# A change to a kernel

A Trainium2 kernel in raw Bass. Each change is traced through the code before it is run; then its result is given, and at the end why.

## The inputs

From the reference program:

~~~python
kernel_name = 'mk_seq_postln_d2_jaxref_r8_896d1f'
~~~

The reference program's inputs, by name, type and shape:

~~~text
L0_attn_x: float32 [32, 256, 128]
L0_attn_w_qkv: float32 [128, 384]
L0_attn_b_qkv: float32 [384]
L0_attn_a_q: float32 [8, 16]
L0_attn_b_q: float32 [16, 8]
L0_attn_a_v: float32 [8, 16]
L0_attn_b_v: float32 [16, 8]
L0_attn_w_proj: float32 [128, 128]
L0_attn_b_proj: float32 [128]
L0_ffn_gate_w: float32 [8, 128]
L0_ffn_w1: float32 [8, 128, 128]
L0_ffn_b1: float32 [8, 128]
L0_ffn_w2: float32 [8, 128, 128]
L0_ffn_b2: float32 [8, 128]
L1_attn_w_qkv: float32 [128, 384]
L1_attn_w_proj: float32 [128, 128]
L1_ffn_signatures_raw: float32 [64, 128]
L1_ffn_knot_values: float32 [8]
L1_ffn_temperature: float32 [1]
L1_ffn_compress_w1: float32 [128, 32]
L1_ffn_compress_b1: float32 [32]
L1_ffn_compress_w2: float32 [32, 2]
L1_ffn_compress_b2: float32 [2]
L1_ffn_spline_w1: float32 [64, 2, 16]
L1_ffn_spline_b1: float32 [64, 16]
L1_ffn_spline_w2: float32 [64, 16, 1]
L1_ffn_spline_b2: float32 [64, 1]
L1_ffn_directions: float32 [64, 128]
L1_ffn_norm_gamma: float32 [128]
L1_ffn_norm_beta: float32 [128]
L1_ffn_output_scale: float32 [1]
~~~

## The kernel

This version passes the check below. Parts that the changes do not touch are left out, as marked.

~~~python
from contextlib import ExitStack
import concourse.bass as bass
import numpy as np
from concourse import mybir
F32 = mybir.dt.float32
BF16 = mybir.dt.bfloat16
I32 = mybir.dt.int32
ALU = mybir.AluOpType
ACT = mybir.ActivationFunctionType
AX_X = mybir.AxisListType.X
P = 128
B, N, C = 32, 256, 128
H, D = 16, 8
# ... lines 14 to 19 left out
PARTS = 3
KROWS = PARTS * PARTS * D
MROWS = 2
# ... lines 23 to 25 left out
SLOTS = 3
# ... lines 27 to 36 left out
DEPTH = 5
# ... lines 38 to 43 left out
    def has(self, lag):
        return self.loop or 0 <= self.off - lag < self.total
    def seq(self, lag, k=1, c=0):
        return self.i * (self.slots * k) + (k * (self.off - lag) + c)
    def slot(self, lag):
        return (self.off - lag) % self.slots
    def turn(self, lag, k=16, c=0):
        return self.i * k + (k * ((self.off - lag) // self.slots + 1) + c)
def apart(eng, mem):
    eng.sem_inc(mem["apart"], 1)
def wait(eng, sem, value):
    if not isinstance(value, int) or value > 0:
        eng.wait_ge(sem, value)
def pipeline(eng, step, slots=SLOTS, depth=DEPTH, total=B, ahead=1):
    first = depth
    loops = (total - ahead - first) // slots
    for s in range(first):
        step(Step(0, s, slots, total))
    with eng.Fori(0, loops) as i:
        for r in range(slots):
            step(Step(i, first + r, slots, total))
    for s in range(first + slots * loops, total + depth - 1):
        step(Step(0, s, slots, total))
def attention(nc, name, mem, causal, x_dram, lora, rope):
    at = AT[name]
    x_all, wqk, wv, wo, bqk, bv, bo = (mem[k] for k in ("x_all", "wqk", "wv", "wo", "bqk", "bv", "bo"))
    ident, ident_h, mask_qk, mask_kq = (mem[k] for k in ("ident", "ident_h", "mask_qk", "mask_kq"))
# ... lines 71 to 73 left out
    with ExitStack() as ctx:
        def sb(label, shape, dt=F32):
            return ctx.enter_context(nc.sbuf_tensor(f"{name}_{label}", shape, dt))
        def sem(label):
            return nc.alloc_semaphore(name=f"{name}_{label}")
        scratch = nc.dram_tensor(f"{name}_scratch", (SLOTS, K_BLOCK + 2 * PARTS - 1, P, N), BF16, kind="Internal").ap()
        x_in, q_st, k_st, v_sb = (mem[k] for k in ("x_in", "q_st", "k_st", "v_sb"))
        xT = sb("xT", [P, SLOTS, N])
# ... lines 82 to 113 left out
        xT_ready, qk_ready, v_ready, rows_ready, mT_ready, cols_ready, pv_ready, o_ready, onT_ready, y_ready = (
            sem(x) for x in ("xT_ready", "qk_ready", "v_ready", "rows_ready", "mT_ready", "cols_ready", "pv_ready",
                             "o_ready", "onT_ready", "y_ready"))
        xT_kept, qk_kept, v_kept, max_kept, mhi_kept, mparts_kept, mT_kept, probs_kept, oT_kept = (
            sem(x) for x in ("xT_kept", "qk_kept", "v_kept", "max_kept", "mhi_kept", "mparts_kept", "mT_kept",
# ... lines 119 to 135 left out
        def _(sp):
            def load_x(st, lag):
                wait(sp, xT_ready, st.seq(lag, c=1 - SLOTS))
# ... lines 139 to 141 left out
            def step(st):
# ... lines 143 to 148 left out
                if st.has(1):
# ... lines 150 to 152 left out
                    wait(sp, cols_ready, st.seq(SLOTS + 1, H, H))
                    for j in range(PARTS):
                        rows = slice(PARTS * D * j, PARTS * D * (j + 1))
# ... lines 156 to 159 left out
                if st.has(2) and x_dram is not None:
                    sp.dma_start(x_all[:, bass.ds(st.seq(2, TB), TB), :],
                                 x_dram[:, bass.ds(st.seq(2, TB), TB), :]).then_inc(x_old_loaded[st.slot(2)], 16)
# ... lines 163 to 166 left out
                if st.has(0):
# ... lines 168 to 170 left out
                    wait(sp, q_stacked[sl], st.turn(SLOTS, 16 * STACKS))
                    apart(sp, mem)
                    wait(sp, k_stacked[sl], st.turn(SLOTS, 16 * STACKS))
# ... lines 174 to 181 left out
        def _(pool):
            def step(st):
                if st.has(4) and x_dram is not None:
                    wait(pool, y_kept, st.seq(4))
# ... lines 186 to 235 left out
        def _(act):
            def step(st):
                for n in range(H):
                    if st.has(3):
                        u, j = n // 4, n % 4
                        act.wait_ge(cols_ready, st.seq(3, H, n + 1))
                        if j == 0:
                            wait(act, pv_ready, st.seq(3, 4, u + 1 - PROBS))
                        nc.scalar.activation(probs_of(st, 3, u)[:, j, 0:W], col_ps[:, n % 2, 0:W], ACT.Exp,
                                             scale=scale).then_inc(probs_kept, 1)
                    if n == at["act_xT"] and st.has(0):
                        act.wait_ge(xT_ready, st.seq(0, c=1))
                        wait(act, v_ready, st.seq(SLOTS, c=1))
                        nc.scalar.copy(xT[:, st.slot(0), :], in_ps[:, 0:N]).then_inc(xT_kept, 1)
# ... lines 250 to 255 left out
                    for s in range(2):
                        if n == at["act_qk"][s] and st.has(0):
                            if s == 0:
                                act.wait_ge(qk_ready, st.seq(0, c=1))
                                wait(act, rest_kept, st.seq(0))
# ... lines 261 to 264 left out
                            if lora:
                                nc.scalar.activation(qk[:, s, :], in_ps[:, s * N:(s + 1) * N], ACT.Identity,
                                                     bias=bqk[:, s:s + 1]).then_inc(qk_kept, 1)
                            else:
                                nc.scalar.copy(qk[:, s, :], in_ps[:, s * N:(s + 1) * N]).then_inc(qk_kept, 1)
                    for g in range(2):
                        if n == at["act_oT"][g] and st.has(4):
                            act.wait_ge(pv_ready, st.seq(4, 4, 4))
                            wait(act, o_ready, st.seq(4))
                            nc.scalar.copy(oT_sb[:, g * N:(g + 1) * N], out_ps[:, g * N:(g + 1) * N])\
                                .then_inc(oT_kept, 1)
                    if n == at["act_onT"] and st.has(4):
                        act.wait_ge(onT_ready, st.seq(4, c=1))
                        wait(act, y_ready, st.seq(4))
                        nc.scalar.copy(onT_sb[:, :], fin_ps[:, 0:N]).then_inc(onT_kept, 1)
# ... lines 280 to 287 left out
        def _(dve):
            def row_max(st, u):
                p, t = u // TB, u % TB
                if u % NH == 0:
                    wait(dve, mparts_kept, st.seq(2, 2, u // NH - 1))
# ... lines 293 to 298 left out
            def split_max(st, g):
                dve.wait_ge(max_kept, st.seq(2, UNITS, UNITS // 2 * (g + 1)))
                wait(dve, mT_ready, st.seq(3, 2, g + 1))
# ... lines 302 to 306 left out
            def keep_v(st):
                dve.wait_ge(v_ready, st.seq(2, c=1))
                wait(dve, pv_ready, st.seq(2 + SLOTS, 4, 4))
# ... lines 310 to 317 left out
            def normalise_o(st):
                dve.wait_ge(o_ready, st.seq(4, c=1))
                wait(dve, onT_ready, st.seq(4))
# ... lines 321 to 329 left out
            def add_residual(st):
# ... lines 331 to 336 left out
                if name in LN_ON_POOL:
                    wait(dve, ln_kept, st.seq(4, TB))
# ... lines 339 to 376 left out
        def _(pe):
            def transpose_x(st):
# ... lines 379 to 385 left out
                last.then_inc(xT_ready, 1)
# ... lines 387 to 399 left out
            def project_qk(st):
                pe.wait_ge(xT_kept, st.seq(0, c=1))
# ... lines 402 to 436 left out
            def score_rows(st, u):
# ... lines 438 to 442 left out
                wait(pe, max_kept, st.seq(2, UNITS, u + 1 - ROW_BANKS))
# ... lines 444 to 455 left out
            def score_cols(st, n):
# ... lines 457 to 461 left out
                wait(pe, probs_kept, st.seq(3, H, n - 1))
                bank = col_ps[:, n % 2, :]
                rows = KROWS + MROWS
# ... lines 465 to 474 left out
            def sum_values(st, lag, u):
                g, a = u // 2, u % 2
                if u == 0:
                    wait(pe, oT_kept, st.seq(lag, 2))
                    pe.wait_ge(v_kept, st.seq(lag, TB, TB))
                pe.wait_ge(probs_kept, st.seq(lag, H, 4 * u + 4))
                for t in range(TB):
                    first = t * P if causal else 0
                    for j in range(4):
                        h = head(4 * u + j)
                        last = nc.tensor.matmul(out_ps[32 * j:32 * j + 32, g * N + first:(g + 1) * N],
# ... lines 486 to 488 left out
                                                skip_group_check=True)
# ... lines 490 to 521 left out
GT = 8
# ... lines 523 to 527 left out
def moe(nc, mem, w):
    x_all, x_mid, ident = mem["x_all"], mem["x_mid"], mem["ident"]
    with ExitStack() as ctx:
        def sb(label, shape, dt=F32):
            return ctx.enter_context(nc.sbuf_tensor(f"moe_{label}", shape, dt))
        def sem(label):
            return nc.alloc_semaphore(name=f"moe_{label}")
# ... lines 535 to 539 left out
        xT = sb("xT", [P, 2, GT * P])
# ... lines 541 to 574 left out
        xT_ready, xT_kept, gates_ready, gates_kept, logits_ready, logits_kept = (
            sem(x) for x in ("xT_ready", "xT_kept", "gates_ready", "gates_kept", "logits_ready", "logits_kept"))
# ... lines 577 to 583 left out
        exT_ready, exT_kept, h_ready, pre_kept, h_kept, hT_ready, hT_kept, y_ready = (
            sem(x) for x in ("exT_ready", "exT_kept", "h_ready", "pre_kept", "h_kept", "hT_ready", "hT_kept",
# ... lines 586 to 588 left out
        def measure(dve, st, group, counted):
            tiles, j = bass.ds(group * GT, GT), st.slot(0)
# ... lines 591 to 598 left out
            nc.vector.tensor_copy(mean[:, tiles], mv[:, j, :, 0]).then_inc(mean_kept, 1)
            nc.vector.tensor_scalar(var[:, tiles], mv[:, j, :, 1], EPS, None, ALU.add).then_inc(var_kept, 1)
        with nc.Block() as block:
            @block.sync
            def _(sp):
                def step(st):
                    if st.has(0):
                        j = st.slot(0)
                        wait(sp, xT_ready, st.seq(1))
# ... lines 608 to 611 left out
            def _(pool):
# ... lines 613 to 617 left out
                def step(st):
                    if st.has(0):
                        pool.wait_ge(var_kept, st.seq(0, c=1))
                        tiles = bass.ds(st.seq(0, GT), GT)
# ... lines 622 to 630 left out
            def _(pe):
                def step(st):
                    if st.has(0):
                        j = st.slot(0)
                        pe.wait_ge(xs_loaded[j], st.turn(0))
                        wait(pe, xT_kept, st.seq(1, 2))
# ... lines 637 to 639 left out
                        last.then_inc(xT_ready, 1)
                    if st.has(1):
# ... lines 642 to 644 left out
                        pe.wait_ge(xT_kept, st.seq(1, 2, 2))
                        wait(pe, gates_kept, st.seq(2))
                        for g in range(4):
                            last = nc.tensor.matmul(g_ps[32 * g:32 * g + 32, j, 0:2 * P], gate_T[:, :],
                                                    xT[:, j, 2 * g * P:(2 * g + 2) * P], start=True, stop=True,
                                                    skip_group_check=True)
                        last.then_inc(gates_ready, 1)
                    if st.has(2):
                        j = st.slot(2)
                        pe.wait_ge(gates_kept, st.seq(2, c=1))
                        wait(pe, logits_kept, st.seq(3))
# ... lines 656 to 664 left out
            def _(act):
# ... lines 666 to 668 left out
                def step(st):
                    if st.has(0):
                        j = st.slot(0)
                        act.wait_ge(xT_ready, st.seq(0, c=1))
                        wait(act, gates_ready, st.seq(1))
                        for b in range(2):
                            nc.scalar.copy(xT[:, j, b * 512:(b + 1) * 512], t_ps[:, j, b, :]).then_inc(xT_kept, 1)
                    if st.has(1):
                        j = st.slot(1)
                        act.wait_ge(gates_ready, st.seq(1, c=1))
                        wait(act, logits_ready, st.seq(2))
                        nc.scalar.copy(gates_sb[:, j, :], g_ps[:, j, 0:2 * P]).then_inc(gates_kept, 1)
# ... lines 681 to 684 left out
                with act.Fori(0, LN_SPLIT) as i:
                    for t in range(GT):
                        tile = bass.ds(i * GT + t, 1)
                        nc.scalar.activation(x_mid[:, tile, :].rearrange("p t c -> p (t c)"),
                                             x_all[:, tile, :].rearrange("p t c -> p (t c)"), ACT.Identity,
                                             bias=shift[:, tile], scale=rstd[:, tile]).then_inc(ln_kept, 1)
            @block.vector
            def _(dve):
# ... lines 693 to 744 left out
                with dve.Fori(LN_SPLIT, GROUPS) as i:
                    for t in range(GT):
                        tile = bass.ds(i * GT + t, 1)
# ... lines 748 to 752 left out
        with nc.Block() as block:
            @block.sync
            def _(sp):
                with sp.If(sp.value_load(flag[0:1, 0:1], min_val=0, max_val=1) > 0):
                    for n, k in enumerate(("1", "2")):
# ... lines 758 to 760 left out
                        sp.dma_start(e_b[:, n, :, :].rearrange("p e c -> p (e c)"),
                                     bass.AP(b.tensor, b.offset, [[0, P], [1, E * C]])).then_inc(e_loaded, 16)
                    with sp.Fori(0, TILES // MT) as g:
                        sp.wait_ge(experts_done, g + FREE)
                        sp.dma_start(e_x[:, :, :], x_all[:, bass.ds(g * MT, MT), :]).then_inc(e_x_loaded, 16)
# ... lines 766 to 769 left out
            def _(pe):
                with pe.If(pe.value_load(flag[0:1, 0:1], min_val=0, max_val=1) > 0):
                    for s in (h_ready, hT_ready, y_ready):
                        pe.sem_inc(s, FREE)
                    pe.wait_ge(e_loaded, 64)
                    for n in range(2):
                        for half in range(2):
# ... lines 777 to 779 left out
                            for q in range(E // 2):
                                last = nc.tensor.transpose(t_ps[:, 0, k % 2, q * P:(q + 1) * P],
                                                           e_w[:, n, half * E // 2 + q, :], ident[:, :])
                            last.then_inc(ewT_ready, 1)
                    pe.wait_ge(ewT_kept, 4)
                    with pe.Fori(0, TILES // MT) as g:
                        pe.wait_ge(e_x_loaded, g * 16 + 16)
                        pe.wait_ge(exT_kept, g + FREE)
                        for t in range(MT):
                            last = nc.tensor.transpose(t_ps[:, 0, 0, t * P:(t + 1) * P], e_x[:, t, :], ident[:, :])
                        last.then_inc(exT_ready, 1)
                        pe.wait_ge(exT_kept, g + (1 + FREE))
                        apart(pe, mem)
                        with pe.Fori(0, E) as e:
                            pe.wait_ge(pre_kept, g * E + e + FREE)
                            for t in range(MT):
                                last = nc.tensor.matmul(t_ps[:, 0, 1, t * P:(t + 1) * P], e_xT[:, t * P:(t + 1) * P],
                                                        e_wT[:, 0, bass.ds(e, 1), :].rearrange("p e c -> p (e c)"),
                                                        start=True, stop=True)
                            last.then_inc(h_ready, 1)
                            pe.wait_ge(h_kept, g * E + (e + (1 + FREE)))
                            pe.wait_ge(hT_kept, g * E + e + FREE)
                            for t in range(MT):
                                last = nc.tensor.transpose(t_ps[:, 1, 0, t * P:(t + 1) * P], e_h[:, t, :],
                                                           ident[:, :])
# ... lines 805 to 807 left out
                            for t in range(MT):
                                last = nc.tensor.matmul(t_ps[:, 1, 1, t * P:(t + 1) * P], e_hT[:, t * P:(t + 1) * P],
                                                        e_wT[:, 1, bass.ds(e, 1), :].rearrange("p e c -> p (e c)"),
# ... lines 811 to 825 left out
            def _(act):
                with act.If(act.value_load(flag[0:1, 0:1], min_val=0, max_val=1) > 0):
                    for s in (exT_kept, h_kept, hT_kept):
                        act.sem_inc(s, FREE)
                    for k in range(4):
                        act.wait_ge(ewT_ready, k + 1)
                        nc.scalar.copy(e_wT[:, k // 2, k % 2 * 4:k % 2 * 4 + 4, :].rearrange("p e c -> p (e c)"),
                                       t_ps[:, 0, k % 2, :]).then_inc(ewT_kept, 1)
                    with act.Fori(0, TILES // MT) as g:
                        act.wait_ge(exT_ready, g + 1)
                        act.wait_ge(h_ready, g * E + FREE)
                        nc.scalar.copy(e_xT[:, :], t_ps[:, 0, 0, :]).then_inc(exT_kept, 1)
                        with act.Fori(0, E) as e:
                            act.wait_ge(pre_kept, g * E + (e + (1 + FREE)))
                            act.wait_ge(hT_ready, g * E + e + FREE)
                            nc.scalar.activation(e_h[:, :, :], e_pre[:, :, :], ACT.Silu).then_inc(h_kept, 1)
                            act.wait_ge(hT_ready, g * E + (e + (1 + FREE)))
                            act.wait_ge(y_ready, g * E + e + FREE)
                            nc.scalar.copy(e_hT[:, :], t_ps[:, 1, 0, :]).then_inc(hT_kept, 1)
# ... lines 845 to 848 left out
            def _(dve):
                with dve.If(dve.value_load(flag[0:1, 0:1], min_val=0, max_val=1) > 0):
# ... lines 851 to 860 left out
                    with dve.Fori(0, TILES // MT) as g:
# ... lines 862 to 864 left out
                        apart(dve, mem)
                        with dve.Fori(0, E) as e:
                            dve.wait_ge(h_ready, g * E + (e + (1 + FREE)))
                            dve.wait_ge(h_kept, g * E + e + FREE)
                            nc.vector.tensor_tensor(
                                e_pre[:, :, :], t_ps[:, 0, 1, :].rearrange("p (t c) -> p t c", c=C),
                                e_b[:, 0, bass.ds(e, 1), :].broadcast_to([P, MT, C]), ALU.add).then_inc(pre_kept, 1)
                            dve.wait_ge(y_ready, g * E + (e + (1 + FREE)))
                            nc.vector.tensor_tensor(
                                e_y[:, :, :], t_ps[:, 1, 1, :].rearrange("p (t c) -> p t c", c=C),
                                e_b[:, 1, bass.ds(e, 1), :].broadcast_to([P, MT, C]), ALU.add).then_inc(y_kept, 1)
                            dve.wait_ge(y_kept, g * E + (e + (1 + FREE)))
                            for t in range(MT):
                                nc.vector.scalar_tensor_tensor(
                                    out=e_acc[:, t, :], in0=e_y[:, t, :],
                                    scalar=weight[:, bass.ds(g * MT + t, 1), bass.ds(e, 1)].rearrange(
# ... lines 881 to 884 left out
                        nc.vector.tensor_tensor(x_all[:, bass.ds(g * MT, MT), :], x_all[:, bass.ds(g * MT, MT), :],
# ... lines 886 to 891 left out
                    with dve.Fori(0, TILES) as t:
                        tile = bass.ds(t, 1)
# ... lines 894 to 900 left out
NT = 64
TPC = 8
NC = NT // TPC
COMP = 32
GRID = 16
KNOTS = 8
W1, B1, W2, B2, DIR = 0, 2 * GRID, 3 * GRID, 4 * GRID, 4 * GRID + 1
TABLE = DIR + C
NS = NC + NT
AT_H = P - COMP
SG = 4
# ... lines 912 to 918 stand in the diff
    sigs, cb1, cw2, table = (mem[k] for k in ("sigs", "cb1", "cw2", "table"))
# ... lines 920 to 932 stand in the diff
                       (W2, w["L1_ffn_spline_w2"].rearrange("t g one -> t (g one)")),
                       (B2, w["L1_ffn_spline_b2"]), (DIR, w["L1_ffn_directions"])):
            eng.dma_start(table[rows, at:at + of.shape[1]], of).then_inc(mem["ffn_loaded"], 16)
def spline_tables(nc, dve, mem, tmp, chain):
    above, below, sums, table_rest = tmp
    rawT, knots, rises, temp, sigs, table, table_hm, table_l, out_scale = (
        mem[k] for k in ("rawT", "knots", "rises", "temp", "sigs", "table", "table_hm", "table_l", "out_scale"))
# ... lines 940 to 944 left out
    dve.wait_ge(mem["ffn_loaded"], 16 * SPLINE_LOADS)
# ... lines 946 to 949 left out
    then(nc.vector.tensor_tensor(sigs[:, NC:NS], rawT[:, :], above[:, :], ALU.add))
    by_tile = sigs[:, NC:NS].rearrange("p (c t) -> p t c", t=TPC)
# ... lines 952 to 956 left out
    then(nc.vector.tensor_tensor(sigs[:, 0:NC], above[:, 0:NC], below[:, 0:NC], ALU.subtract))
# ... lines 958 to 968 left out
def spline_ffn(nc, mem, w, out_tiles):
    x_all, ident, ident_h = mem["x_mid"], mem["ident"], mem["ident_h"]
    knots, rises, temp, sigs, cb1, cw2, cb2, table_hm, table_l, gamma, beta = (
        mem[k] for k in ("knots", "rises", "temp", "sigs", "cb1", "cw2", "cb2", "table_hm", "table_l", "gamma",
                         "beta"))
    x_beta = mem["x_all"]
    with ExitStack() as ctx:
        def sb(label, shape, dt=F32):
            return ctx.enter_context(nc.sbuf_tensor(f"ffn_{label}", shape, dt))
        def sem(label):
            return nc.alloc_semaphore(name=f"ffn_{label}")
# ... lines 980 to 988 stand in the diff
        onehot = sb("onehot", [P, TILES, 2, NT], BF16)
        value, pos, low, val, rise, equal, score, cluster, local = (
            sb(x, [P, TILES, TPC]) for x in ("value", "pos", "low", "val", "rise", "equal", "score", "cluster",
                                            "local"))
        top = sb("top", [P, TILES])
        equals = [equal] + [sb(f"equal{n}", [P, TILES, TPC]) for n in (1, 2)]
        ohT = sb("ohT", [P, SPLINE_SLOTS, RG * P], BF16)
        rows = sb("rows", [P, SPLINE_SLOTS, RG, TABLE])
        bent = sb("bent", [P, 2, RG, GRID])
        mag = sb("mag", [P, RG])
        y = sb("y", [P, SPLINE_SLOTS, RG, C])
        z = sb("z", [P, SPLINE_SLOTS, RG, C])
        stats = sb("stats", [P, 2, RG, 6])
        mv = sb("mv", [P, 2, RG, 2])
        var = sb("var", [P, 2, RG])
        rstd = sb("rstd", [P, SPLINE_SLOTS, 2, RG])
# ... lines 1005 to 1025 stand in the diff
                    if st.has(0):
                        j = st.slot(0)
                        wait(sp, xT_ready, st.seq(1))
                        sp.dma_start(xs[:, j, :, :], x_all[:, bass.ds(st.seq(0, SG), SG), :])\
                            .then_inc(xs_loaded[j], 16)
                scored(sp, step)
            @block.gpsimd
            def _(pool):
# ... lines 1034 to 1038 left out
                with pool.Fori(0, TILES // RG) as i:
                    tiles = bass.ds(i * RG, RG)
                    nc.gpsimd.tensor_tensor(x_beta[:, tiles, :], x_all[:, tiles, :],
# ... lines 1042 to 1044 left out
            def _(pe):
                def step(st):
                    if st.has(0):
                        j = st.slot(0)
                        pe.wait_ge(xs_loaded[j], st.turn(0))
                        wait(pe, xT_kept, st.seq(1))
                        for t in range(SG):
                            last = nc.tensor.transpose(t_ps[:, j, t * P:(t + 1) * P], xs[:, j, t, :], ident[:, :])
                        last.then_inc(xT_ready, 1)
# ... lines 1054 to 1083 stand in the diff
                def step(st):
# ... lines 1085 to 1103 stand in the diff
                for k in range(2):
                    act.wait_ge(pos_ready, k + 1)
                    nc.scalar.activation(pos[:, :, :], value[:, :, :], ACT.Exp).then_inc(exp_kept, 1)
            @block.vector
            def _(dve):
                done = [0]
                def issue(ins):
                    ins.then_inc(chain, 1)
                    done[0] += 1
                    return done[0]
                def then(ins):
# ... lines 1115 to 1134 stand in the diff
                    return ap.unsqueeze(2).broadcast_to([P, TILES, TPC])
                def calibrate(of, k):
                    nc.vector.tensor_scalar(value[:, :, :], of, temp[:, :], 88.0, ALU.mult, ALU.min)\
                        .then_inc(pos_ready, 1)
                    dve.wait_ge(exp_kept, k + 1)
                    then(nc.vector.tensor_scalar(pos[:, :, :], pos[:, :, :], 1.0, None, ALU.add))
# ... lines 1141 to 1179 left out
                then(nc.vector.tensor_tensor(big[:, :, :].rearrange("p n (c t) -> p n c t", c=NC),
                                             scores[:, :, NC:NS].rearrange("p n (c t) -> p n c t", c=NC),
# ... lines 1182 to 1200 left out
        def steps(eng, step):
            pipeline(eng, step, SPLINE_SLOTS, SPLINE_DEPTH, BENT_GROUPS, 0)
        with nc.psum_tensor("ffn_o_ps", [P, SPLINE_SLOTS, 512], F32) as o_ps, \
                nc.psum_tensor("ffn_r_ps", [P, RG // 2, 512], F32) as r_ps, nc.Block() as block:
            @block.sync
            def _(sp):
                def step(st):
                    if st.has(5):
                        sp.wait_ge(o_kept, st.seq(5, RG, RG))
                        tiles = bass.ds(st.seq(5, RG), RG)
                        sp.dma_start(out_tiles[:, tiles, :], x_all[:, tiles, :]).then_inc(stored, 16)
# ... lines 1212 to 1214 left out
            def _(pe):
                def step(st):
                    if st.has(0):
                        b = st.slot(0)
                        wait(pe, ohT_kept, st.seq(SPLINE_SLOTS, c=1))
                        for t in range(RG):
                            last = nc.tensor.transpose(
                                o_ps[:, b, t * P // 2:(t + 1) * P // 2].bitcast(BF16),
                                onehot[:, bass.ds(st.seq(0, RG, t), 1), :, :].rearrange("p n k t -> p (n k t)"),
# ... lines 1224 to 1226 left out
                        wait(pe, rows_kept, st.seq(0, RG // 2))
                        for t in range(RG):
                            to = r_ps[:, t // 2, t % 2 * TABLE:(t % 2 + 1) * TABLE]
                            one = ohT[:, st.slot(0), t * P:(t + 1) * P]
                            nc.tensor.matmul(to, one, table_hm[:, :], start=True, stop=False)
                            last = nc.tensor.matmul(to, one, table_l[:, :], start=False, stop=True)
# ... lines 1233 to 1235 left out
            def _(act):
                def step(st):
                    if st.has(0):
                        sl = st.slot(0)
                        act.wait_ge(ohT_ready, st.seq(0, c=1))
                        nc.scalar.copy(ohT[:, sl, :], o_ps[:, sl, 0:RG * P // 2].bitcast(BF16)).then_inc(ohT_kept, 1)
                    if st.has(2):
                        sl = st.slot(2)
                        act.wait_ge(shift_kept, st.seq(1))
                        wait(act, o_kept, st.seq(2 + SPLINE_SLOTS, RG, RG))
                        for t in range(RG):
                            nc.scalar.activation(z[:, sl, t, :], y[:, sl, t, :], ACT.Identity,
                                                 bias=shift[:, st.slot(1), 0, t:t + 1],
                                                 scale=rstd[:, st.slot(1), 0, t:t + 1]).then_inc(norm_kept, 1)
                    if st.has(0):
                        sl = st.slot(0)
                        act.wait_ge(rows_ready, st.seq(0, c=1))
                        wait(act, y_kept, st.seq(SPLINE_SLOTS, RG, RG))
                        for b in range(RG // 2):
                            nc.scalar.copy(rows[:, sl, 2 * b:2 * b + 2, :].rearrange("p t n -> p (t n)"),
                                           r_ps[:, b, 0:2 * TABLE]).then_inc(rows_kept, 1)
                    if st.has(5):
                        act.wait_ge(shift_kept, st.seq(1))
                        for t in range(RG):
                            x = x_all[:, bass.ds(st.seq(5, RG, t), 1), :].rearrange("p t c -> p (t c)")
                            nc.scalar.activation(x, z[:, st.slot(5), t, :], ACT.Identity,
                                                 bias=shift[:, st.slot(1), 1, t:t + 1],
# ... lines 1263 to 1265 left out
            def _(pool):
                def step(st):
                    if st.has(3):
# ... lines 1269 to 1276 left out
                        nc.gpsimd.tensor_tensor(z[:, sl, :, :], z[:, sl, :, :],
                                                x_beta[:, bass.ds(st.seq(3, RG), RG), :], ALU.add)\
# ... lines 1279 to 1286 left out
            def _(dve):
# ... lines 1288 to 1290 left out
                def moments(st, lag, k):
                    dve.wait_ge(stats_kept[k], st.seq(lag, RG, RG))
                    apart(dve, mem)
# ... lines 1294 to 1305 left out
                def step(st):
                    sl = st.slot(1)
                    if st.has(1):
                        dve.wait_ge(rows_kept, st.seq(1, RG // 2, RG // 2))
                        for k in range(2):
                            nc.vector.tensor_tensor(bent[:, k, :, :], rows[:, sl, :, W1 + k * GRID:W1 + (k + 1) * GRID],
# ... lines 1312 to 1326 left out
                        nc.vector.tensor_tensor(mag[:, :], mag[:, :], rows[:, sl, :, B2], ALU.add).then_inc(mag_kept, 1)
# ... lines 1328 to 1330 left out
                    if st.has(1):
                        wait(dve, norm_kept, st.seq(1 + SPLINE_SLOTS, RG, RG))
                        for t in range(RG):
                            nc.vector.scalar_tensor_tensor(
                                out=y[:, sl, t, :], in0=rows[:, sl, t, DIR:TABLE], scalar=mag[:, t:t + 1],
                                in1=x_all[:, bass.ds(st.seq(1, RG, t), 1), :].rearrange("p t c -> p (t c)"),
# ... lines 1337 to 1349 left out
def prepare(nc, mem, w):
    with ExitStack() as ctx:
        def sb(label, shape, dt=F32):
            return ctx.enter_context(nc.sbuf_tensor(f"prep_{label}", shape, dt))
        def sem(label):
            return nc.alloc_semaphore(name=f"prep_{label}")
# ... lines 1356 to 1370 left out
        ps = ctx.enter_context(nc.psum_tensor("prep_ps", [P, 4, 512], F32))
# ... lines 1372 to 1380 left out
        def _(sp):
# ... lines 1382 to 1386 left out
            bias = w["L0_attn_b_qkv"].rearrange("(s f one) -> s f one", s=3, one=1)
            sp.dma_start(b_col[:, 0:1], bias[0]).then_inc(loaded, 16)
            sp.dma_start(b_col[:, 1:2], bias[2]).then_inc(loaded, 16)
            sp.dma_start(b_col[:, 2:3], bias[1]).then_inc(loaded, 16)
# ... lines 1391 to 1395 left out
            sp.dma_start(mem["bo0"][:, :], bass.AP(bo.tensor, bo.offset, [[0, P], [1, C]])).then_inc(loaded_late, 16)
# ... lines 1397 to 1406 left out
        def _(pool):
            for t in (mem["ident"], mem["ident_h"], mem["mask_qk"], mem["mask_kq"]):
                nc.gpsimd.memset(t[:], 0.0).then_inc(zeroed, 1)
            nc.gpsimd.memset(diagonal[:, :], 1.0).then_inc(zeroed, 1)
            nc.gpsimd.memset(mem["sigs"][:, :], 0.0).then_inc(zeroed, 1)
            nc.gpsimd.memset(mem["cw2"][:, :], 0.0).then_inc(zeroed, 1)
# ... lines 1413 to 1415 left out
            for t in (mem["ident"], mem["ident_h"]):
# ... lines 1417 to 1433 left out
            for a in range(2):
                one = v_sb[:, :, :, :].rearrange("p s t (q c) -> p (s t q) c", c=64)[:, :, 41 * a + D:41 * a + D + 1]
                nc.gpsimd.memset(one, 1.0).then_inc(cleared, 1)
        @block.vector
        def _(dve):
# ... lines 1439 to 1455 left out
            nc.vector.tensor_tensor(g_q[:, :].rearrange("p (d h) -> p d h", d=D),
                                    lora[:, 0, :].rearrange(heads_last, d=D),
                                    mem["ident"][:, :].rearrange(heads_last, d=D), ALU.add).then_inc(folded, 1)
            nc.vector.tensor_tensor(g_v[:, :], lora[:, 1, :], mem["ident"][:, :], ALU.add).then_inc(folded, 1)
            nc.vector.tensor_copy(by_feature[:, :].rearrange("p (d h) -> p d h", d=D),
                                  mem["ident"][:, :].rearrange(heads_last, d=D)).then_inc(folded, 1)
# ... lines 1462 to 1475 left out
        def _(pe):
# ... lines 1477 to 1482 left out
            for s, of in enumerate((0, 2)):
                last = nc.tensor.transpose(ps[:, 2, s * P:(s + 1) * P], w_raw[0][:, of, :], mem["ident"][:, :])
# ... lines 1485 to 1494 left out
            nc.tensor.transpose(ps[:, 0, 2 * P:2 * P + NT], raw[:, :], mem["ident"][0:NT, 0:NT])\
                .then_inc(rawT_ready, 1)
def build(nc, w, out):
    with ExitStack() as ctx:
        def sb(label, shape, dt=F32):
            return ctx.enter_context(nc.sbuf_tensor(label, shape, dt))
        mem = {"x_all": sb("x_all", [P, TILES, C]), "x_mid": sb("x_mid", [P, TILES, C]),
               "ident": sb("ident", [P, P]), "ident_h": sb("ident_h", [P, P], BF16),
               "mask_qk": sb("mask_qk", [P, 2, P], BF16), "mask_kq": sb("mask_kq", [P, 2, P], BF16),
               "cos": sb("cos", [P, N]), "sin": sb("sin", [P, N]),
               "minus_half": sb("minus_half", [P, TILES])}
        for n in range(2):
            mem |= {f"wqk{n}": sb(f"wqk{n}", [P, 2, P]), f"wv{n}": sb(f"wv{n}", [P, C]), f"wo{n}": sb(f"wo{n}", [P, C])}
        mem |= {"bqk0": sb("bqk0", [P, 2]), "bv0": sb("bv0", [P, C]), "bo0": sb("bo0", [P, C])}
# ... lines 1509 to 1515 stand in the diff
                "gamma": sb("gamma", [P, C]), "beta": sb("beta", [P, C]), "out_scale": sb("out_scale", [P, 1])}
        mem["ffn_loaded"] = ctx.enter_context(nc.semaphore("ffn_loaded"))
        mem["apart"] = ctx.enter_context(nc.semaphore("apart"))
        mem["x_loaded"] = [ctx.enter_context(nc.semaphore(f"x_loaded{j}")) for j in range(SLOTS)]
        w = dict(w, x_tiles=w["L0_attn_x"].rearrange("b (t p) c -> p (b t) c", p=P))
        def layer(n):
            return mem | {"x_all": mem["x_mid"] if n else mem["x_all"]} | {k: mem.get(f"{k}{n}") for k in ("wqk", "wv", "wo", "bqk", "bv", "bo")}
        out_tiles = out.rearrange("b (t p) c -> p (b t) c", p=P)
        with ExitStack() as shared:
            def held(label, shape, dt=F32):
                return shared.enter_context(nc.sbuf_tensor(label, shape, dt))
# ... lines 1527 to 1557 left out
~~~

## The check

Each version is built for the chip and then run in the instruction-level simulator with its race detector on. The run must end, and the outputs must be finite and agree with the reference within bounds. A version can fail by a data race, a semaphore race, a deadlock, NaN or inf, wrong values, a read of memory that it has not written, or a refusal by the build. The simulator fills memory that was never written with NaN and refuses most reads of bytes that still belong to an earlier tile.

## Change 1, to the kernel above

~~~diff
--- before.py
+++ after.py
@@ -912,7 +912,7 @@
 RG = 4
 SPLINE_SLOTS = 4
 SPLINE_DEPTH = 6
-SPLINE_LOADS = 9 + 2 * 5
+SPLINE_LOADS = 7 + 2 * SG + 2 * 5
 def load_spline(eng, mem, w):
     def wide(ap, n):
         return bass.AP(ap.tensor, ap.offset, [[0, P], [1, n]])
@@ -920,13 +920,16 @@
     for to, of in ((mem["knots"][:, :], wide(w["L1_ffn_knot_values"], KNOTS)),
                    (mem["temp"][:, :], wide(w["L1_ffn_temperature"], 1)),
                    (sigs[:, AT_H:P], w["L1_ffn_compress_w1"]),
-                   (cb1[AT_H:P, :], w["L1_ffn_compress_b1"].rearrange("(n one) -> n one", one=1)),
-                   (cw2[AT_H:P, 0:2], w["L1_ffn_compress_w2"]),
                    (mem["cb2"][:, :], wide(w["L1_ffn_compress_b2"], 2)),
                    (mem["gamma"][:, :], wide(w["L1_ffn_norm_gamma"], C)),
                    (mem["beta"][:, :], wide(w["L1_ffn_norm_beta"], C)),
                    (mem["out_scale"][:, :], wide(w["L1_ffn_output_scale"], 1))):
         eng.dma_start(to, of).then_inc(mem["ffn_loaded"], 16)
+    for t in range(SG):
+        rows = slice(COMP * t, COMP * (t + 1))
+        eng.dma_start(cb1[rows, :], w["L1_ffn_compress_b1"].rearrange("(n one) -> n one", one=1))\
+            .then_inc(mem["ffn_loaded"], 16)
+        eng.dma_start(cw2[rows, 2 * t:2 * t + 2], w["L1_ffn_compress_w2"]).then_inc(mem["ffn_loaded"], 16)
     for half in range(2):
         rows = slice(half * NT, (half + 1) * NT)
         for at, of in ((W1, w["L1_ffn_spline_w1"].rearrange("t i g -> t (i g)")), (B1, w["L1_ffn_spline_b1"]),
@@ -980,9 +983,7 @@
         rank = sb("rank", [P, TPC])
         xs = sb("xs", [P, 2, SG, C])
         xT = sb("xT", [P, 2, SG * P])
-        sT = sb("sT", [NS, 2, SG * P])
-        hT = sb("hT", [P, 2, SG * P])
-        compT = sb("compT", [P, 2, P])
+        hT = sb("hT", [P, 2, P])
         scores = sb("scores", [P, TILES, NS])
         comp = sb("comp", [P, TILES, 2])
         big = sb("big", [P, TILES, NT])
@@ -1005,21 +1006,19 @@
         shift = sb("shift", [P, SPLINE_SLOTS, 2, RG])
         consts, chain = sem("consts"), sem("chain")
         xs_loaded = [sem(f"xs_loaded{j}") for j in range(2)]
-        xT_ready, xT_kept, products_ready, h_kept, sT_kept = (
-            sem(x) for x in ("xT_ready", "xT_kept", "products_ready", "h_kept", "sT_kept"))
-        compT_ready, compT_kept, scores_ready, scores_kept = (
-            sem(x) for x in ("compT_ready", "compT_kept", "scores_ready", "scores_kept"))
+        xT_ready, xT_kept, h_ready, h_kept = (sem(x) for x in ("xT_ready", "xT_kept", "h_ready", "h_kept"))
+        scores_ready, scores_kept, hidden_ready, hidden_kept = (
+            sem(x) for x in ("scores_ready", "scores_kept", "hidden_ready", "hidden_kept"))
         x_beta_kept, mv_cleared = sem("x_beta_kept"), sem("mv_cleared")
         pos_ready, exp_kept, comp_ready, comp_kept = (
             sem(x) for x in ("pos_ready", "exp_kept", "comp_ready", "comp_kept"))
         SPLINE_GROUPS = TILES // SG
         def scored(eng, step):
-            pipeline(eng, step, 2, 5, SPLINE_GROUPS, 0)
+            pipeline(eng, step, 2, 4, SPLINE_GROUPS, 0)
         with nc.psum_tensor("ffn_t_ps", [P, 2, 512], F32) as t_ps, \
-                nc.psum_tensor("ffn_p_ps", [P, 2, 512], F32) as p_ps, \
+                nc.psum_tensor("ffn_h_ps", [P, 2, 512], F32) as h_ps, \
                 nc.psum_tensor("ffn_c_ps", [P, 2, 512], F32) as c_ps, \
                 nc.psum_tensor("ffn_s_ps", [P, 2, 512], F32) as s_ps, nc.Block() as block:
-            COMP_AT = SG * NS
             @block.sync
             def _(sp):
                 def step(st):
@@ -1054,30 +1053,23 @@
                     if st.has(1):
                         j = st.slot(1)
                         pe.wait_ge(xT_kept, st.seq(1, c=1))
-                        wait(pe, h_kept, st.seq(2))
-                        wait(pe, sT_kept, st.seq(2))
-                        nc.tensor.matmul(p_ps[:, j, :], sigs[:, :], xT[:, j, :], start=True, stop=True)\
-                            .then_inc(products_ready, 1)
+                        wait(pe, h_kept, st.seq(3))
+                        for t in range(SG):
+                            last = nc.tensor.matmul(h_ps[COMP * t:COMP * (t + 1), j, 0:P], sigs[:, AT_H:P],
+                                                    xT[:, j, t * P:(t + 1) * P], start=True, stop=True,
+                                                    skip_group_check=True)
+                        last.then_inc(h_ready, 1)
+                        wait(pe, scores_kept, st.seq(3))
+                        for t in range(SG):
+                            last = nc.tensor.matmul(s_ps[:, j, t * NS:(t + 1) * NS], xT[:, j, t * P:(t + 1) * P],
+                                                    sigs[:, 0:NS], start=True, stop=True)
+                        last.then_inc(scores_ready, 1)
                     if st.has(2):
                         j = st.slot(2)
                         pe.wait_ge(h_kept, st.seq(2, c=1))
-                        wait(pe, compT_kept, st.seq(3))
-                        apart(pe, mem)
-                        for t in range(SG):
-                            last = nc.tensor.matmul(c_ps[32 * t:32 * t + 32, j, 0:P], cw2[AT_H:P, :],
-                                                    hT[AT_H:P, j, t * P:(t + 1) * P], start=True, stop=True,
-                                                    tile_position=(AT_H, 32 * t), skip_group_check=True)
-                        last.then_inc(compT_ready, 1)
-                    if st.has(3):
-                        j = st.slot(3)
-                        pe.wait_ge(sT_kept, st.seq(3, c=1))
-                        pe.wait_ge(compT_kept, st.seq(3, c=1))
-                        wait(pe, scores_kept, st.seq(4, 2))
-                        for t in range(SG):
-                            nc.tensor.transpose(s_ps[:, j, t * NS:(t + 1) * NS], sT[:, j, t * P:(t + 1) * P],
-                                                ident[0:NS, 0:NS])
-                        nc.tensor.transpose(s_ps[:, j, COMP_AT:COMP_AT + P], compT[:, j, :], ident[:, :])\
-                            .then_inc(scores_ready, 1)
+                        wait(pe, hidden_kept, st.seq(4))
+                        nc.tensor.matmul(c_ps[:, j, 0:2 * SG], hT[:, j, :], cw2[:, :], start=True, stop=True)\
+                            .then_inc(hidden_ready, 1)
                 scored(pe, step)
             @block.scalar
             def _(act):
@@ -1085,19 +1077,14 @@
                     if st.has(0):
                         j = st.slot(0)
                         act.wait_ge(xT_ready, st.seq(0, c=1))
-                        wait(act, products_ready, st.seq(1))
+                        wait(act, scores_ready, st.seq(2))
                         nc.scalar.copy(xT[:, j, :], t_ps[:, j, :]).then_inc(xT_kept, 1)
                     if st.has(1):
                         j = st.slot(1)
-                        act.wait_ge(products_ready, st.seq(1, c=1))
-                        wait(act, compT_ready, st.seq(2))
-                        nc.scalar.activation(hT[AT_H:P, j, :], p_ps[AT_H:P, j, :], ACT.Gelu, bias=cb1[AT_H:P, :])\
+                        act.wait_ge(h_ready, st.seq(1, c=1))
+                        wait(act, hidden_ready, st.seq(3))
+                        nc.scalar.activation(hT[:, j, :], h_ps[:, j, 0:P], ACT.Gelu, bias=cb1[:, :])\
                             .then_inc(h_kept, 1)
-                    if st.has(2):
-                        j = st.slot(2)
-                        act.wait_ge(compT_ready, st.seq(2, c=1))
-                        wait(act, scores_ready, st.seq(3))
-                        nc.scalar.copy(compT[:, j, :], c_ps[:, j, 0:P]).then_inc(compT_kept, 1)
                 scored(act, step)
                 act.wait_ge(comp_ready, 1)
                 nc.scalar.activation(comp[:, :, :], comp[:, :, :], ACT.Tanh).then_inc(comp_kept, 1)
@@ -1115,20 +1102,19 @@
                     dve.wait_ge(chain, issue(ins))
                 dve.wait_ge(consts, TPC)
                 def step(st):
-                    if st.has(3):
-                        j, tiles = st.slot(3), bass.ds(st.seq(3, SG), SG)
-                        dve.wait_ge(scores_ready, st.seq(3, c=1))
+                    if st.has(1):
+                        j, tiles = st.slot(1), bass.ds(st.seq(1, SG), SG)
+                        dve.wait_ge(scores_ready, st.seq(1, c=1))
                         nc.vector.tensor_copy(scores[:, tiles, :].rearrange("p t n -> p (t n)"),
-                                              s_ps[:, j, 0:COMP_AT]).then_inc(scores_kept, 1)
-                        nc.vector.tensor_copy(comp[:, tiles, :], s_ps[:, j, COMP_AT:COMP_AT + P].rearrange(
-                            "p (t m) -> p t m", m=32)[:, :, 0:2]).then_inc(scores_kept, 1)
-                    if st.has(1):
-                        j = st.slot(1)
-                        dve.wait_ge(products_ready, st.seq(1, c=1))
-                        wait(dve, scores_ready, st.seq(2))
-                        nc.vector.tensor_copy(sT[:, j, :], p_ps[0:NS, j, :]).then_inc(sT_kept, 1)
+                                              s_ps[:, j, 0:SG * NS]).then_inc(scores_kept, 1)
+                    if st.has(2):
+                        j, tiles = st.slot(2), bass.ds(st.seq(2, SG), SG)
+                        dve.wait_ge(hidden_ready, st.seq(2, c=1))
+                        nc.vector.tensor_copy(comp[:, tiles, :], c_ps[:, j, 0:2 * SG].rearrange(
+                            "p (t m) -> p t m", m=2)).then_inc(hidden_kept, 1)
                 scored(dve, step)
-                dve.wait_ge(scores_kept, 2 * SPLINE_GROUPS)
+                dve.wait_ge(scores_kept, SPLINE_GROUPS)
+                dve.wait_ge(hidden_kept, SPLINE_GROUPS)
                 nc.vector.tensor_tensor(comp[:, :, :], comp[:, :, :], cb2[:, :].unsqueeze(1).broadcast_to([P, TILES, 2]),
                                         ALU.add).then_inc(comp_ready, 1)
                 def over(ap):
@@ -1509,7 +1495,7 @@
         mem |= {"rawT": sb("rawT", [P, NT]), "knots": sb("knots", [P, KNOTS]), "temp": sb("temp", [P, 1]),
                 "sigs": sb("sigs", [P, P]),
                 "cb1": sb("cb1", [P, 1]),
-                "cw2": sb("cw2", [P, 32]),
+                "cw2": sb("cw2", [P, 2 * SG]),
                 "cb2": sb("cb2", [P, 2]),
                 "table": sb("table", [P, TABLE]), "table_hm": sb("table_hm", [P, TABLE], BF16),
                 "table_l": sb("table_l", [P, TABLE], BF16), "rises": sb("rises", [P, KNOTS - 1]),
~~~

### Trace

1. Hunks in order.
- `SPLINE_LOADS` becomes `7 + 2 * SG + 2 * 5`; `cb1` and `cw2` are loaded by a loop over four 32-row blocks.
- `sT` and `compT` go; `hT` shrinks to `[P, 2, P]`.
- Semaphores `products_ready`, `sT_kept`, `compT_ready`, `compT_kept` go; `h_ready`, `hidden_ready`, `hidden_kept` come. Depth goes from 5 to 4. `ffn_p_ps` becomes `ffn_h_ps`, still 2 banks.
- PE: lag 1 does the hidden matmuls into `h_ps` and the scores into `s_ps`; lag 2 does `c_ps`; lag 3 and one `apart` go.
- ACT: a new wait before the `xT` copy, Gelu on all partitions, no `compT` copy.
- DVE: `scores` copied at lag 1, `comp` at lag 2, two final waits.
- `cw2` becomes `[P, 2 * SG]`.

2. Do the load counts agree? The tuple now lists knots, temp, sigs, cb2, gamma, beta and out_scale, which is 7. The loop adds 2 × 4 = 8 and the tables 2 × 5 = 10. The total is 25, and `SPLINE_LOADS` is 7 + 8 + 10 = 25. `dve.wait_ge(mem["ffn_loaded"], 16 * SPLINE_LOADS)` is met exactly.

3. Are `cb1` and `cw2` fully written? `cb1[rows, :]` covers rows 0–31, 32–63, 64–95 and 96–127. `cw2[rows, 2t:2t+2]` fills only diagonal blocks; the rest comes from `nc.gpsimd.memset(mem["cw2"][:, :], 0.0).then_inc(zeroed, 1)`. The wait of the loader on `zeroed` is in left-out lines; that pair of memset and load existed before on the same buffer, but the deciding wait cannot be read here.

4. Is the arithmetic right? For tile t the hidden matmul has stationary `sigs[:, AT_H:P]` (128 × 32) and moving `xT` (128 × 128), giving 32 hidden rows at partitions 32t. Gelu with a per-partition `cb1` yields `hT` of 128 × 128. `hT.T @ cw2` gives 128 tokens by 8 columns, with columns 2t and 2t+1 from tile t only. The DVE view `(t m)` with m=2 reads that layout. The scores matmul `xT.T @ sigs[:, 0:72]` gives token rows directly, so no transpose is needed. The values agree with the intent.

5. Are the operands legal? `h_ps` outputs start at partitions 0, 32, 64 and 96, the column-tile starts the Trainium skill gives for TensorE. Widths are 128, 288 and 8 fp32 values, all inside one 512-value bank. Every matmul is a single `start=True, stop=True`, so cleared written-bits of a bank lose no open sum. PSUM use remains 4 × 2 = 8 banks. SBUF shrinks overall.

6. Loop shape: `TILES` is 64, so there are 16 groups. `first=4`, `loops=(16-0-4)//2=6`, covering s=4..15, and the tail is s=16..18. The largest working lag is 2, finishing at s=17. In the loop, `seq(4)` starts at 0. Every group is done once, and `scores_kept` and `hidden_kept` both reach 16, the final wait values.

7. Can it deadlock? At step s PE lag 1 needs `xT_kept` ≥ s, made by ACT step s-1 from PE transposes of step s-1. Lag 2 needs `h_kept` ≥ s-1, made by ACT step s-1 from `h_ready` ≥ s-1, PE step s-1. DVE only follows PE. No cycle appears.

8. Is `xT` safe? ACT at step s overwrites the slot of group s-2. It waits `scores_ready` ≥ `seq(2)` = s-2, which covers groups up to s-3 only. Yet it also waits `xT_ready` ≥ s+1, set by transposes of step s, which PE issues after the scores of group s-2 (step s-1). The Trainium skill's TensorE page says matmuls start and complete in program order, so the short wait is covered by `act.wait_ge(xT_ready, st.seq(0, c=1))`.

9. Is `hT` safe? ACT at lag 1 writes group s-1 over group s-3. `hidden_ready` ≥ s-3 covers up to s-4. But `act.wait_ge(h_ready, st.seq(1, c=1))` asks for s, set in PE step s, after the hidden matmul of group s-3 in step s-1. Closed by the same PE order.

10. Is `h_ps` safe? PE at step s writes group s-1 over group s-3, and `wait(pe, h_kept, st.seq(3))` asks s-3, meaning groups up to s-4. In step s-1, however, PE passed `pe.wait_ge(h_kept, st.seq(2, c=1))` with value s-2, which covers group s-3. The earlier PE wait closes it.

11. Is `s_ps` safe? At step s, PE writes group s-1 into slot (s-1)%2, whose last reader is the DVE copy of group s-3. `wait(pe, scores_kept, st.seq(3))` asks s-3. One increment comes per group, so that value proves groups 0..s-4 only. At s=3, group 2 goes to slot 0; the value is 0, and `wait` emits nothing for it. Group 0's copy out of slot 0 may still be pending. At s=4, group 3 goes to slot 1 with value 1, proving group 0 and not group 1. At the last, s=16, group 15 asks 13, proving up to 12, while group 13 shares its slot.

12. Does another edge order that DVE read? The PE waits are `xs_loaded`, `xT_kept`, `h_kept`, `scores_kept` and `hidden_kept`. The first comes from DMA, gated on `xT_ready`; the next two come from ACT, whose waits are all on PE semaphores. ACT and SP never wait on DVE in this loop. `hidden_kept` in step s-1 asks (s-1)-4 = s-5, proving hidden group s-6, copied in DVE step s-4, after which scores had reached group s-5. Group s-3 remains unproved. The removed form waited `st.seq(4, 2)` at lag 3, which is one group further on. So DVE reads bank `s_ps[:, j]` while PE may write it, on different engines and the same bank.

13. Is `c_ps` any better? Lag 2 writes group s-2 over group s-4, with `wait(pe, hidden_kept, st.seq(4))` asking s-4, proving up to s-5. The scores wait of step s proves DVE scores group s-4, in DVE step s-3, whose predecessors include hidden group s-6 at most. The hidden copy of group s-4 comes in DVE step s-2. This is a second unordered pair.

14. Weighing: the loads, shapes, values and termination close, and three short waits are covered by PE order or an earlier wait. The `scores_kept` and `hidden_kept` waits are one group short with no covering chain. `s_ps` is met first, at s=3, where no wait exists at all. The missing edge holds on every schedule, though timing may let the copy finish early. The forecast is a data race on `s_ps` between the PE matmul and the DVE copy.

Verdict before the run: it fails with a data race (chance of passing: 7 in 100).

### Result

The version failed with a data race.

~~~text
PsumBankConflict: PSUM bank conflict (core 0): PE WRITE(ffn_s_ps) and the earlier DVE READ(ffn_s_ps) both use PSUM bank 6, partitions 0-31, and nothing orders them: the earlier instruction is DVE instruction #2221 and engine PE is only synchronized with DVE instructions through #2220.
Prior Instruction I-11127 : DVE TensorCopy wait:S[ffn_scores_ready]>=1 out=[dt.float32@ffn_scores_set:[[4608, 128], [1, 288]]] in=[dt.float32@ffn_s_ps_set:[[1024, 128], [1, 288]]]  update:S[ffn_scores_kept]++1
Current Instruction I-10978 :  PE Matmult out=[dt.float32@ffn_s_ps_set:[[1024, 128], [1, 72]]] in=[dt.float32@sigs_set:[[128, 128], [1, 72]], dt.float32@ffn_xT_set:[[1024, 128], [1, 128]]] start_tensor_calc=True stop_tensor_calc=True tile_size=(128, 128) tile_position=(0, 0) 
~~~

## Trying a fix

Steps 11 and 12 found it: DVE #2221 (I-11127, `ffn_scores_ready`>=1) is group 0's copy; PE Matmult I-10978 rewrites bank 6, synchronized only through #2220. Five slot waits stand one group short, including step 13's; each needs one smaller lag.

~~~diff
--- before.py
+++ after.py
@@ -1054,5 +1054,5 @@
                         j = st.slot(1)
                         pe.wait_ge(xT_kept, st.seq(1, c=1))
-                        wait(pe, h_kept, st.seq(3))
+                        wait(pe, h_kept, st.seq(2))
                         for t in range(SG):
                             last = nc.tensor.matmul(h_ps[COMP * t:COMP * (t + 1), j, 0:P], sigs[:, AT_H:P],
@@ -1060,5 +1060,5 @@
                                                     skip_group_check=True)
                         last.then_inc(h_ready, 1)
-                        wait(pe, scores_kept, st.seq(3))
+                        wait(pe, scores_kept, st.seq(2))
                         for t in range(SG):
                             last = nc.tensor.matmul(s_ps[:, j, t * NS:(t + 1) * NS], xT[:, j, t * P:(t + 1) * P],
@@ -1068,5 +1068,5 @@
                         j = st.slot(2)
                         pe.wait_ge(h_kept, st.seq(2, c=1))
-                        wait(pe, hidden_kept, st.seq(4))
+                        wait(pe, hidden_kept, st.seq(3))
                         nc.tensor.matmul(c_ps[:, j, 0:2 * SG], hT[:, j, :], cw2[:, :], start=True, stop=True)\
                             .then_inc(hidden_ready, 1)
@@ -1078,10 +1078,10 @@
                         j = st.slot(0)
                         act.wait_ge(xT_ready, st.seq(0, c=1))
-                        wait(act, scores_ready, st.seq(2))
+                        wait(act, scores_ready, st.seq(1))
                         nc.scalar.copy(xT[:, j, :], t_ps[:, j, :]).then_inc(xT_kept, 1)
                     if st.has(1):
                         j = st.slot(1)
                         act.wait_ge(h_ready, st.seq(1, c=1))
-                        wait(act, hidden_ready, st.seq(3))
+                        wait(act, hidden_ready, st.seq(2))
                         nc.scalar.activation(hT[:, j, :], h_ps[:, j, 0:P], ACT.Gelu, bias=cb1[:, :])\
                             .then_inc(h_kept, 1)
~~~

At step s `scores_kept` now asks s-2, proving group s-3 copied, and `hidden_kept` asks s-3, proving group s-4. DVE makes both in step s-2, and the ACT waits need only PE step s-1, so no cycle arises. Final counts and space stay the same. The remaining risk is a fault the early stop hid, such as in the order of the `cw2` clear and load, whose wait is in left-out lines; it looks small. Chance of passing: 88 in 100.

The patched version passed the check.

The run confirms that the patched version passes the simulator check; it was not run on a chip. The patch cures both unordered pairs, and no hunk was run alone. "each needs one smaller lag" is false: two of the five do, while steps 8 to 10 show `h_kept`, `scores_ready` and `hidden_ready` already covered. What it gives up is the unsafe overlap of PE with the DVE copies. The printed waits of this loop show no other short one.

## Why change 1 failed

The Trainium skill's PSUM page asks that two engines be ordered per bank and quadrant. Before the change `wait(pe, scores_kept, st.seq(4, 2))` at lag 3 and `wait(pe, compT_kept, st.seq(3))` at lag 2 gave that order. The page measures a collision error and wrong data on trn2, so a run on the chip could raise that error and return wrong data if the accesses overlap. No chip run is shown.

The trace in hindsight. Steps 11 and 12 decided it. Step 13's second fault, `wait(pe, hidden_kept, st.seq(4))`, recounts as real, though no message reports it and it was not run separately. The patched version does not have it, since `st.seq(3)` asks s-3. Step 3 left open the loader's wait on `zeroed`, whose lines are left out; the message does not bear on it, and the patched version shows no fault there in the simulator. Step 6 took `TILES` as 64 from a left-out line, which B, N and P support.

To carry over. When stages of a two-slot pipeline are re-timed, recompute for each slot, in PSUM or in SBUF, the count that proves its last reader finished: a write at lag L needs every increment of the groups up to lag L+2, so `seq(L + 1)` at one increment per group or `seq(L + 1, k)` at k, unless another edge covers it.
